# A change to a kernel

A Trainium2 kernel in raw Bass. Each change is traced through the code before it is run; then its result is given, and at the end why.

## The inputs

The reference program's inputs, by name, type and shape:

~~~text
L0_attn_x: float32 [2, 1024, 512]
L0_attn_w_q: float32 [512, 512]
L0_attn_w_k: float32 [512, 512]
L0_attn_w_v: float32 [512, 512]
L0_attn_w_o: float32 [512, 512]
L0_ffn_weight: float32 [512, 512]
L0_ffn_bias: float32 [512]
L0_ffn_ln_gamma: float32 [512]
L0_ffn_ln_beta: float32 [512]
~~~

## The kernel

This version passes the check below.

~~~python
from contextlib import ExitStack
import concourse.bass as bass
from concourse import mybir
F32 = mybir.dt.float32
F16 = mybir.dt.float16
ALU = mybir.AluOpType
ACT = mybir.ActivationFunctionType
AX = mybir.AxisListType
BATCH, T, C, HEADS = 2, 1024, 512, 16
D = C // HEADS
P = 128
TILES = T // P
CC = C // P
HALF = 512
BLOCKS = T // HALF
GH = P // D
GROUPS = HEADS // GH
SETS = 3
LN_EPS = 1e-5
Q_EPS = 1e-5
W_SCALE = 64.0
QK_SCALE = 16.0
CTX_SCALE = 16.0
EXP_SCALE = float(D) ** -0.5 / (QK_SCALE * QK_SCALE)
MAX_SCALE = 2048.0
MASK_ROW = 3 * D
MAX_ROW = MASK_ROW + TILES
ROWS_A = MAX_ROW
ROWS_B = MAX_ROW + 2
STEPS = 48
A_START, B_START = 6, 18
SUM_LAG, PV_LAG = 5, 7
P_PLACES = 3
A_ORDER = [(i, half) for i in range(TILES) for half in range(i // 4 + 1)]
A_UNITS = len(A_ORDER)
B_ORDER = [(half, j) for half in range(BLOCKS) for j in range(4 * half + 4)]
LAST_STEP = STEPS * (GROUPS + 2) + B_START + PV_LAG + 2
O_START = STEPS * (GROUPS + 1) + B_START + 28
DVE_LINKS = 3 * TILES + 2 * HEADS
def macaron(nc, x, w_q, w_k, w_v, w_o, w_f, bias, gamma, beta, cos_t, sin_t, ident_in, ident16_in,
            q_rows, k_rows, spread, out):
    ctx = ExitStack()
    with ctx:
        def sb(name, shape, dt):
            return ctx.enter_context(nc.sbuf_tensor(name, shape, dt))
        def sem(name):
            return ctx.enter_context(nc.semaphore(name))
        xs = sb("xs", [P, TILES, C], F32)
        xh = sb("xh", [P, CC, T], F16)
        xl = sb("xl", [P, CC, T], F16)
        vs = sb("vs", [P, TILES, C], F32)
        ch = sb("ch", [P, GROUPS, T], F16)
        cl = sb("cl", [P, GROUPS, T], F16)
        wh = sb("wh", [P, 4, CC, C], F16)
        wl = sb("wl", [P, 4, CC, C], F16)
        wt = sb("wt", [P, CC, C], F16)
        cos_s = sb("cos_s", [P, T], F32)
        sin_s = sb("sin_s", [P, T], F32)
        qst = sb("qst", [P, SETS, GH, T], F16)
        kst = sb("kst", [P, SETS, GH, T], F16)
        rhl = sb("rhl", [P, 2, 2, HALF], F16)
        t1 = sb("t1", [P, 2, HALF], F32)
        big = sb("big", [P, 32 * 256], F32)
        y = big[:, 0:4096].rearrange("p (b t c) -> p b t c", b=2, t=4)
        f = big[:, 4096:8192].rearrange("p (b c n) -> p b c n", b=BLOCKS, c=CC)
        probs = big[:, 0:6144].rearrange("p (s h n) -> p s h n", s=P_PLACES, h=GH)
        rot = big[:, 6144:7168].rearrange("p (s n) -> p s n", s=2)
        rec = big[:, 7168:7680]
        cf = big[:, 7680:8192]
        fh, fl = xh, xl
        stage = [xs[:, 4:8, :],
                 qst[:, 0, :, :].rearrange("p h t -> p (h t)").bitcast(F32).rearrange("p (a b) -> p a b", a=4),
                 ch[:, :, :].rearrange("p g t -> p (g t)").bitcast(F32).rearrange("p (a b) -> p a b", a=4),
                 cl[:, :, :].rearrange("p g t -> p (g t)").bitcast(F32).rearrange("p (a b) -> p a b", a=4)]
        wf_s = xs[:, 0:4, :]
        wtg = xl[:, 0:2, :].rearrange("p a t -> p (a t)").rearrange("p (a b) -> p a b", a=4)
        biasb = sb("biasb", [P, C], F32)
        ident = sb("ident", [P, P], F32)
        ident16 = sb("ident16", [P, P], F16)
        ones = sb("ones", [P, P], F32)
        gam = sb("gam", [P, CC], F32)
        bet = sb("bet", [P, CC], F32)
        sums = sb("sums", [P, 4], F32)
        stats = sb("stats", [P, TILES, 6], F32)
        mv = sb("mv", [P, TILES, 2], F32)
        var_e = sb("var_e", [P, TILES], F32)
        half_neg = sb("half_neg", [P, TILES], F32)
        rstd = sb("rstd", [P, TILES], F32)
        rmax = sb("rmax", [P, HEADS * A_UNITS], F32)
        mparts = sb("mparts", [P, 2, 2, TILES], F16)
        mrows = sb("mrows", [2 * TILES, 2, P], F16)
        hold = sb("hold", [P, 6], F32)
        bank = [ctx.enter_context(nc.psum_tensor(f"bank{i}", [P, HALF], F32)) for i in range(8)]
        pa = bank[0:3]
        pb = bank[3:5]
        acc = bank[5]
        psum = bank[6]
        pp = bank[7]
        tr = [t[:, :] for t in bank[0:4]]
        pf = [bank[4], bank[6]]
        pv = [bank[5], bank[6]]
        pw = [bank[7], bank[2]] * 2 + [bank[7], bank[5]] * 2
        s_const = sem("s_const")
        s_bias = sem("s_bias")
        s_w = [sem(f"s_w{i}") for i in range(5)]
        s_rows = sem("s_rows")
        s_pool0 = sem("s_pool0")
        s_abs = sem("s_abs")
        s_tot = sem("s_tot")
        s_tern = sem("s_tern")
        s_wh = sem("s_wh")
        s_wl = sem("s_wl")
        s_x = [sem(f"s_x{i}") for i in range(BLOCKS)]
        s_link = sem("s_link")
        s_aggr = sem("s_aggr")
        s_var = sem("s_var")
        s_rstd = sem("s_rstd")
        s_y = sem("s_y")
        s_xb = sem("s_xb")
        s_ytr = sem("s_ytr")
        s_f = sem("s_f")
        s_fl = sem("s_fl")
        s_ffn = sem("s_ffn")
        s_xup = sem("s_xup")
        s_xtr = sem("s_xtr")
        s_xh = sem("s_xh")
        s_xl = sem("s_xl")
        s_v = sem("s_v")
        s_vs = sem("s_vs")
        s_proj = sem("s_proj")
        s_rot = sem("s_rot")
        s_spread = [sem(f"s_spread{i}") for i in range(2)]
        s_rope = sem("s_rope")
        s_rh = sem("s_rh")
        s_rl = sem("s_rl")
        s_stack = [sem(f"s_stack{i}") for i in range(4)]
        s_qa = sem("s_qa")
        s_max = sem("s_max")
        s_mp = sem("s_mp")
        s_mtr = sem("s_mtr")
        s_mrows = sem("s_mrows")
        s_mdma = [sem(f"s_mdma{i}") for i in range(GH)]
        s_qb = sem("s_qb")
        s_eb = sem("s_eb")
        s_sum = sem("s_sum")
        s_pv = sem("s_pv")
        s_ln = sem("s_ln")
        s_rec = sem("s_rec")
        s_cf = sem("s_cf")
        s_ch = sem("s_ch")
        s_cl = sem("s_cl")
        s_o = sem("s_o")
        s_oup = sem("s_oup")
        s_out = sem("s_out")
        STORED = 16 * TILES
        block = ctx.enter_context(nc.Block())
        def proj_unit(k, lag=0):
            g, r = divmod(k - lag, STEPS)
            if 0 <= g < GROUPS and r % A_UNITS < 6:
                return g, r // A_UNITS, r % A_UNITS
        def proj_after(k, lag):
            u = proj_unit(k, lag)
            return u[:2] if u and u[2] == 5 else None
        def v_unit(k, lag=0):
            g, r = divmod(k - lag, STEPS)
            if 0 <= g < BLOCKS and r % A_UNITS >= 6:
                return 4 * g + r // A_UNITS, r % A_UNITS - 6
        def o_unit(k, lag=0):
            r, i = divmod(k - lag - O_START, 6)
            if 0 <= r < 4:
                return r, i
        def a_unit(k):
            g, r = divmod(k - A_START, STEPS)
            if 1 <= g <= GROUPS:
                return g - 1, r // A_UNITS, *A_ORDER[r % A_UNITS]
        def max_head(k, lag):
            t = a_unit(k - lag)
            return t[:2] if t and t[2:] == A_ORDER[-1] else None
        def b_unit(k):
            g, r = divmod(k - B_START, STEPS)
            if 2 <= g < GROUPS + 2:
                half, j = B_ORDER[r // GH]
                q0 = max(half * HALF, j * P)
                return g - 2, r // GH, r % GH, half, j, q0, (half + 1) * HALF - q0
        def pv_step(k, lag):
            t = b_unit(k - lag)
            return (t[0], t[1], *t[3:]) if t and t[2] == 0 else None
        def ctx_half(k, lag=1):
            s = pv_step(k - lag, PV_LAG)
            return (s[0], s[2]) if s and s[3] == 4 * s[2] + 3 else None
        @block.sync
        def _(sp):
            sp.dma_start(wf_s, w_f.rearrange("(a p) o -> p a o", p=P)).then_inc(s_w[4], 16)
            sp.sem_inc(s_o, 1)
            sp.sem_inc(s_out, 16)
            with sp.Fori(0, BATCH) as b:
                sp.wait_ge(s_o, b * TILES + 1)
                for bl in range(BLOCKS):
                    sp.dma_start(vs[:, 4 * bl:4 * bl + 4, :],
                                 x[bass.ds(b, 1), bl * HALF:(bl + 1) * HALF, :].rearrange("b (t p) c -> p (b t) c", p=P)
                                 ).then_inc(s_x[bl], 16)
                for k in range(LAST_STEP):
                    if u := proj_after(k, 6):
                        g, m = u
                        n = 4 * g + m
                        sp.wait_ge(s_rl, b * 16 + n + 1)
                        if n >= 2:
                            g2, m2 = divmod(n - 2, 4)
                            sp.wait_ge(s_stack[m2], (b * GROUPS + g2 + 1) * 16)
                        low, again = (slice(0, 3, 2), 1) if m % 2 else (slice(0, 2), 2)
                        sp.dma_start(spread[n % 2, low].rearrange("a p t -> p a t"), rhl[:, n % 2, :, :]
                                     ).then_inc(s_spread[n % 2], 16)
                        sp.dma_start(spread[n % 2, again], rhl[:, n % 2, 0, :]).then_inc(s_spread[n % 2], 16)
                    if u := proj_after(k, 9):
                        g, m = u
                        n = 4 * g + m
                        dst, cols = (kst if m % 2 else qst), slice(m // 2 * HALF, (m // 2 + 1) * HALF)
                        sp.wait_ge(s_spread[n % 2], (b * 8 + n // 2 + 1) * 32)
                        if g >= SETS:
                            sp.wait_ge(s_qb, b * STEPS * GROUPS + STEPS * (g - SETS + 1))
                        sp.dma_start(dst[0:MASK_ROW, g % SETS, :, cols],
                                     spread[n % 2].rearrange("a (d h) t -> (a d) h t", h=GH)).then_inc(s_stack[m], 16)
                    if e := max_head(k, 6):
                        g, h = e
                        n = GH * g + h
                        sp.wait_ge(s_mrows, b * 16 + n + 1)
                        sp.dma_start(qst[MAX_ROW:ROWS_B, g % SETS, h, :], mrows[:, n % 2, :]).then_inc(s_mdma[h], 16)
        @block.gpsimd
        def _(pool):
            pool.memset(ones[:, :], 1.0).then_inc(s_pool0, 1)
            pool.memset(half_neg[:, :], -0.5).then_inc(s_pool0, 1)
            pool.wait_ge(s_pool0, 2)
            pool.wait_ge(s_bias, 16)
            pool.tensor_scalar(biasb[:, :], biasb[:, :], 0.5, None, ALU.mult).then_inc(s_pool0, 1)
            pool.wait_ge(s_pool0, 3)
            with pool.Fori(0, BATCH) as b:
                def rstd_of(bl, i):
                    cols = slice(4 * bl, 4 * bl + 4)
                    pool.wait_ge(s_var, b * 6 + i + 1)
                    pool.tensor_tensor(rstd[:, cols], var_e[:, cols], half_neg[:, cols], ALU.pow).then_inc(s_rstd, 1)
                def add_bias(bl, n, rows):
                    pool.wait_ge(s_y, b * 24 + n)
                    for r in range(4 * bl, 4 * bl + 4):
                        pool.tensor_tensor(xs[:, r, :], rows[:, r, :], biasb[:, :], ALU.add).then_inc(s_xb, 1)
                rstd_of(0, 0)
                rstd_of(1, 1)
                pool.wait_ge(s_out, b * STORED + 16)
                add_bias(0, 4, vs)
                add_bias(1, 8, vs)
                rstd_of(0, 2)
                rstd_of(1, 3)
                for k in range(LAST_STEP):
                    if u := proj_after(k, 2):
                        n = 4 * u[0] + u[1]
                        pool.wait_ge(s_rot, b * 16 + n + 1)
                        pool.tensor_tensor(t1[:, n % 2, :], t1[:, n % 2, :], rot[:, n % 2, :], ALU.add).then_inc(s_rope, 1)
                    if u := proj_after(k, 5):
                        n = 4 * u[0] + u[1]
                        pool.wait_ge(s_rh, b * 16 + n + 1)
                        pool.tensor_tensor(rhl[:, n % 2, 1, :], t1[:, n % 2, :], rhl[:, n % 2, 0, :], ALU.subtract
                                           ).then_inc(s_rl, 1)
                    if c := ctx_half(k, 5):
                        g, half = c
                        cols = slice(half * HALF, (half + 1) * HALF)
                        pool.wait_ge(s_ch, b * 8 + 2 * g + half + 1)
                        pool.tensor_tensor(cl[:, g, cols], cf, ch[:, g, cols], ALU.subtract).then_inc(s_cl, 1)
                for bl in range(BLOCKS):
                    rstd_of(bl, 4 + bl)
                    add_bias(bl, 20 + 4 * bl, xs)
                pool.wait_ge(s_xup, b * 16 + 16)
        @block.scalar
        def _(act):
            nc.scalar.preload_act_table_set("natural_log_exp_and_others")
            for i, w in enumerate((w_q, w_k, w_v, w_o)):
                act.dma_start(stage[i], w.rearrange("(a p) o -> p a o", p=P)).then_inc(s_w[i], 16)
            act.dma_start(biasb[:, :], bias.broadcast_to([P, C])).then_inc(s_bias, 16)
            act.dma_start(ident[:, :], ident_in).then_inc(s_const, 16)
            act.dma_start(ident16[:, :], ident16_in).then_inc(s_const, 16)
            act.dma_start(gam[:, :], gamma).then_inc(s_const, 16)
            act.dma_start(bet[:, :], beta).then_inc(s_const, 16)
            act.dma_start(cos_s[:, :], cos_t).then_inc(s_const, 16)
            act.dma_start(sin_s[:, :], sin_t).then_inc(s_const, 16)
            for i in range(4):
                act.wait_ge(s_w[i], 16)
                nc.scalar.activation(wh[:, i, :, :], stage[i], ACT.Copy, scale=W_SCALE).then_inc(s_wh, 1)
            act.wait_ge(s_wl, 2)
            for stack, first, last, rows in ((qst, MASK_ROW, MAX_ROW, q_rows), (kst, MASK_ROW, ROWS_B, k_rows)):
                act.dma_start(stack[first:last, :, :, :].rearrange("r s h t -> r (s h) t"),
                              rows.rearrange("r (a t) -> r a t", a=1).broadcast_to([last - first, SETS * GH, T])
                              ).then_inc(s_rows, 16)
            with act.Fori(0, BATCH) as b:
                def scale_shift(n_t):
                    bl = n_t // CC % 2
                    cols = slice(bl * HALF, (bl + 1) * HALF)
                    for cc in range(CC):
                        act.wait_ge(s_ytr, b * 16 + n_t + cc + 1)
                        nc.scalar.activation(fh[:, cc, cols], tr[cc], ACT.Identity, bias=bet[:, cc:cc + 1],
                                             scale=gam[:, cc:cc + 1])
                        nc.scalar.activation(f[:, bl, cc, :], tr[cc], ACT.Identity, bias=bet[:, cc:cc + 1],
                                             scale=gam[:, cc:cc + 1]).then_inc(s_f, 1)
                def x_high(bl):
                    for cc in range(CC):
                        act.wait_ge(s_xtr, b * 8 + CC * bl + cc + 1)
                        nc.scalar.activation(xh[:, cc, bl * HALF:(bl + 1) * HALF], tr[cc], ACT.Copy).then_inc(s_xh, 1)
                act.wait_ge(s_const, 16 * 6)
                scale_shift(0)
                scale_shift(CC)
                x_high(0)
                x_high(1)
                for k in range(LAST_STEP):
                    if (v := v_unit(k, 1)) and v[1] == 5:
                        r = v[0]
                        act.wait_ge(s_v, b * TILES + r + 1)
                        nc.scalar.activation(vs[:, r, :], pv[r % 2][:, :], ACT.Copy, scale=1.0 / W_SCALE).then_inc(s_vs, 1)
                    if t := b_unit(k):
                        g, st, h, half, j, q0, n = t
                        u = STEPS * g + GH * st + h
                        act.wait_ge(s_qb, b * 192 + u + 1)
                        if 12 * g + st >= P_PLACES:
                            act.wait_ge(s_pv, b * 48 + 12 * g + st + 1 - P_PLACES)
                        nc.scalar.activation(probs[:, st % P_PLACES, h, 0:n], pb[u % 2][:, 0:n], ACT.Exp,
                                             scale=EXP_SCALE).then_inc(s_eb, 1)
                    if u := proj_after(k, 4):
                        n = 4 * u[0] + u[1]
                        act.wait_ge(s_rope, b * 16 + n + 1)
                        if n >= 2:
                            act.wait_ge(s_spread[n % 2], (b * 8 + n // 2) * 32)
                        nc.scalar.activation(rhl[:, n % 2, 0, :], t1[:, n % 2, :], ACT.Copy).then_inc(s_rh, 1)
                    if c := ctx_half(k, 0):
                        n = 2 * c[0] + c[1]
                        act.wait_ge(s_sum, b * 48 + 12 * c[0] + 4 + 8 * c[1])
                        if n:
                            act.wait_ge(s_cf, b * 8 + n)
                        nc.scalar.activation(rec, psum[:, :], ACT.Ln).then_inc(s_ln, 1)
                        act.wait_ge(s_ln, b * 8 + n + 1)
                        nc.scalar.activation(rec, rec, ACT.Exp, scale=-1.0).then_inc(s_rec, 1)
                    if c := ctx_half(k, 4):
                        g, half = c
                        act.wait_ge(s_cf, b * 8 + 2 * g + half + 1)
                        nc.scalar.activation(ch[:, g, half * HALF:(half + 1) * HALF], cf, ACT.Copy).then_inc(s_ch, 1)
                scale_shift(2 * CC)
                scale_shift(3 * CC)
                for r in range(TILES):
                    act.wait_ge(s_xup, b * 16 + TILES + r + 1)
                    act.dma_start(out[bass.ds(b, 1), r * P:(r + 1) * P, :].rearrange("b p c -> p (b c)"), xs[:, r, :]).then_inc(s_out, 16)
            act.wait_ge(s_out, BATCH * STORED + 16)
        @block.vector
        def _(dve):
            dve.wait_ge(s_w[4], 16)
            nc.vector.tensor_reduce(sums[:, 0:1], wf_s, AX.XY, ALU.add, apply_absolute_value=True).then_inc(s_abs, 1)
            dve.wait_ge(s_tot, 1)
            nc.vector.tensor_scalar(sums[:, 1:2], pp[:, 0:1], 1.0 / (C * C), Q_EPS, ALU.mult, ALU.add).then_inc(s_abs, 1)
            dve.wait_ge(s_abs, 2)
            nc.vector.tensor_scalar(sums[:, 2:3], sums[:, 1:2], 0.5, None, ALU.mult).then_inc(s_abs, 1)
            nc.vector.tensor_scalar(sums[:, 3:4], sums[:, 1:2], -0.5, None, ALU.mult).then_inc(s_abs, 1)
            dve.wait_ge(s_abs, 4)
            nc.vector.tensor_scalar(wtg, wf_s, sums[:, 2:3], None, ALU.is_gt).then_inc(s_abs, 1)
            dve.wait_ge(s_abs, 5)
            nc.vector.scalar_tensor_tensor(wt[:, :, :], wf_s, sums[:, 3:4], wtg, ALU.is_lt, ALU.subtract).then_inc(s_tern, 1)
            for i in range(4):
                dve.wait_ge(s_wh, i + 1)
                nc.vector.scalar_tensor_tensor(wl[:, i, :, :], stage[i], W_SCALE, wh[:, i, :, :],
                                               ALU.mult, ALU.subtract).then_inc(s_wl, 1)
            with dve.Fori(0, BATCH) as b:
                links = [0]
                def link(ins):
                    links[0] += 1
                    ins.then_inc(s_link, 1)
                    dve.wait_ge(s_link, b * DVE_LINKS + links[0])
                def statistics(bl, n, mul, add, rows=xs):
                    for r in range(4 * bl, 4 * bl + 4):
                        last = nc.vector.bn_stats(stats[:, r, :], rows[:, r, :])
                        last = last.then_inc(s_link, 1)
                        links[0] += 1
                    dve.wait_ge(s_link, b * DVE_LINKS + links[0])
                    nc.vector.memset(hold[:, n - 1:n], 0.0)
                    for r in range(4 * bl, 4 * bl + 4):
                        nc.vector.bn_aggr(mv[:, r, :], stats[:, r, :]).then_inc(s_aggr, 1)
                    dve.wait_ge(s_aggr, b * 24 + 4 * n)
                    cols = slice(4 * bl, 4 * bl + 4)
                    nc.vector.tensor_scalar(var_e[:, cols], mv[:, cols, 1], mul, add, ALU.mult, ALU.add).then_inc(s_var, 1)
                def normalize(bl, n, n_tr, rows=xs):
                    dve.wait_ge(s_rstd, b * 6 + n)
                    if n_tr:
                        dve.wait_ge(*n_tr)
                    for r in range(4 * bl, 4 * bl + 4):
                        nc.vector.tensor_scalar(y[:, bl, r % 4, :], rows[:, r, :], mv[:, r, 0:1], rstd[:, r:r + 1],
                                                ALU.subtract, ALU.mult).then_inc(s_y, 1)
                def f_low(n):
                    bl = n // CC % 2
                    cols = slice(bl * HALF, (bl + 1) * HALF)
                    for cc in range(CC):
                        dve.wait_ge(s_f, b * 16 + n + cc + 1)
                        nc.vector.tensor_tensor(fl[:, cc, cols], f[:, bl, cc, :], fh[:, cc, cols], ALU.subtract
                                                ).then_inc(s_fl, 1)
                def ffn_update(bl, n):
                    for i, r in enumerate(range(4 * bl, 4 * bl + 4)):
                        dve.wait_ge(s_ffn, b * 16 + n + i + 1)
                        dve.wait_ge(s_xb, b * 16 + n + i + 1)
                        nc.vector.scalar_tensor_tensor(xs[:, r, :], pf[r % 2][:, :], -0.5, xs[:, r, :],
                                                       ALU.mult, ALU.add).then_inc(s_xup, 1)
                def attention_update(r):
                    dve.wait_ge(s_o, b * TILES + r + 2)
                    nc.vector.scalar_tensor_tensor(xs[:, r, :], pw[r][:, :], 1.0 / (CTX_SCALE * W_SCALE),
                                                   xs[:, r, :], ALU.mult, ALU.add).then_inc(s_oup, 1)
                TWICE = (1 + LN_EPS, LN_EPS * LN_EPS)
                for bl in range(BLOCKS):
                    dve.wait_ge(s_x[bl], b * 16 + 16)
                    statistics(bl, 1 + bl, *TWICE, vs)
                for bl in range(BLOCKS):
                    normalize(bl, 1 + bl, None, vs)
                for bl in range(BLOCKS):
                    f_low(4 * bl)
                for bl in range(BLOCKS):
                    ffn_update(bl, 4 * bl)
                    dve.wait_ge(s_xup, b * 16 + 4 * bl + 4)
                    statistics(bl, 3 + bl, 1.0, LN_EPS)
                for bl in range(BLOCKS):
                    normalize(bl, 3 + bl, (s_ytr, b * 16 + 4 * bl + 4))
                for bl in range(BLOCKS):
                    for cc in range(CC):
                        n = CC * bl + cc
                        dve.wait_ge(s_xh, b * 8 + n + 1)
                        cols = slice(bl * HALF, (bl + 1) * HALF)
                        nc.vector.tensor_tensor(xl[:, cc, cols], tr[cc], xh[:, cc, cols], ALU.subtract).then_inc(s_xl, 1)
                for k in range(LAST_STEP):
                    if t := a_unit(k):
                        g, h, i, half = t
                        u = STEPS * g + k - A_START - STEPS * (g + 1)
                        at = A_UNITS * (GH * g + h) + i + 4 * half
                        dve.wait_ge(s_qa, b * 192 + u + 1)
                        n = min(HALF, (i + 1) * P - half * HALF)
                        nc.vector.tensor_reduce(rmax[:, at:at + 1], pa[u % 3][:, 0:n], AX.X, ALU.max,
                                                negate=True).then_inc(s_max, 1)
                    if u := proj_after(k, 1):
                        n = 4 * u[0] + u[1]
                        cols = slice(u[1] // 2 * HALF, (u[1] // 2 + 1) * HALF)
                        dve.wait_ge(s_proj, b * 16 + n + 1)
                        if n >= 2:
                            dve.wait_ge(s_rl, b * 16 + n - 1)
                        nc.vector.tensor_tensor(t1[:, n % 2, :], pp[:, :], cos_s[:, cols], ALU.mult)
                        H2 = P // 2
                        nc.vector.tensor_tensor(rot[0:H2, n % 2, :], pp[H2:P, :], sin_s[H2:P, cols], ALU.mult)
                        nc.vector.tensor_tensor(rot[H2:P, n % 2, :], pp[0:H2, :], sin_s[0:H2, cols], ALU.mult
                                                ).then_inc(s_rot, 1)
                    if (o := o_unit(k, 1)) and o[1] == 5:
                        attention_update(o[0])
                    if e := max_head(k, 1):
                        n = GH * e[0] + e[1]
                        s, at = n % 2, A_UNITS * n
                        dve.wait_ge(s_max, b * 192 + A_UNITS * (n + 1))
                        if n >= 2:
                            dve.wait_ge(s_mtr, b * 16 + n - 1)
                        link(nc.vector.tensor_tensor(rmax[:, at + 4:at + 8], rmax[:, at + 4:at + 8],
                                                     rmax[:, at + 8:at + 12], ALU.min))
                        link(nc.vector.tensor_scalar(mparts[:, s, 0, :], rmax[:, at:at + 8], 1.0 / MAX_SCALE, None, ALU.mult))
                        nc.vector.scalar_tensor_tensor(mparts[:, s, 1, :], rmax[:, at:at + 8], 1.0 / MAX_SCALE,
                                                       mparts[:, s, 0, :], ALU.mult, ALU.subtract).then_inc(s_mp, 1)
                    if e := max_head(k, 5):
                        n = GH * e[0] + e[1]
                        dve.wait_ge(s_mtr, b * 16 + n + 1)
                        if n >= 2:
                            g2, h2 = divmod(n - 2, GH)
                            dve.wait_ge(s_mdma[h2], (b * GROUPS + g2 + 1) * 16)
                        nc.vector.tensor_copy(mrows[:, n % 2, :], pp[0:2 * TILES, 0:P // 2].bitcast(F16)).then_inc(s_mrows, 1)
                    if c := ctx_half(k, 2):
                        n = 2 * c[0] + c[1]
                        dve.wait_ge(s_rec, b * 8 + n + 1)
                        dve.wait_ge(s_pv, b * 48 + 12 * c[0] + 4 + 8 * c[1])
                        if n:
                            dve.wait_ge(s_cl, b * 8 + n)
                        nc.vector.scalar_tensor_tensor(cf, acc[:, :], CTX_SCALE, rec, ALU.mult, ALU.mult).then_inc(s_cf, 1)
                dve.wait_ge(s_oup, b * TILES + 4)
                statistics(0, 5, *TWICE)
                normalize(0, 5, None)
                attention_update(4)
                attention_update(5)
                attention_update(6)
                f_low(8)
                attention_update(7)
                dve.wait_ge(s_oup, b * TILES + TILES)
                statistics(1, 6, *TWICE)
                normalize(1, 6, None)
                ffn_update(0, 8)
                f_low(12)
                ffn_update(1, 12)
                assert links[0] == DVE_LINKS, links
        @block.tensor
        def _(pe):
            pe.wait_ge(s_pool0, 1)
            pe.wait_ge(s_abs, 1)
            nc.tensor.matmul(pp[:, 0:1], ones[:, :], sums[:, 0:1], start=True, stop=True).then_inc(s_tot, 1)
            pe.wait_ge(s_const, 16 * 6)
            pe.wait_ge(s_tern, 1)
            pe.wait_ge(s_wl, 4)
            pe.wait_ge(s_rows, 32)
            with pe.Fori(0, BATCH) as b:
                def y_chunks(bl, s_done):
                    for cc in range(CC):
                        for r in range(4):
                            last = nc.tensor.transpose(tr[cc][:, r * P:(r + 1) * P], y[:, bl, r, cc * P:(cc + 1) * P],
                                                       ident[:, :])
                        last.then_inc(s_done, 1)
                def ffn_products(bl, n):
                    pe.wait_ge(s_fl, b * 16 + n + CC)
                    for i in range(4):
                        if n + i >= 2:
                            pe.wait_ge(s_xup, b * 16 + n + i - 1)
                        for a, part in enumerate((fh, fl)):
                            for cc in range(CC):
                                last = nc.tensor.matmul(pf[i % 2][:, :], part[:, cc, (4 * bl + i) * P:(4 * bl + i + 1) * P], wt[:, cc, :],
                                                        start=(a == 0 and cc == 0), stop=(a == 1 and cc == CC - 1))
                        last.then_inc(s_ffn, 1)
                def output_products(r, ns):
                    for n in ns:
                        a, g = divmod(n, GROUPS)
                        last = nc.tensor.matmul(pw[r][:, :], (ch, cl)[PASSES[a][0]][:, g, r * P:(r + 1) * P],
                                                (wh, wl)[PASSES[a][1]][:, 3, g, :], start=(n == 0), stop=(n == 3 * GROUPS - 1))
                    if ns[-1] == 3 * GROUPS - 1:
                        last.then_inc(s_o, 1)
                PASSES = [(0, 0), (1, 0), (0, 1)]
                pe.wait_ge(s_y, b * 24 + 4)
                y_chunks(0, s_ytr)
                pe.wait_ge(s_y, b * 24 + 8)
                pe.wait_ge(s_f, b * 16 + 4)
                y_chunks(1, s_ytr)
                ffn_products(0, 0)
                ffn_products(1, 4)
                for bl in range(BLOCKS):
                    pe.wait_ge(s_y, b * 24 + 12 + 4 * bl)
                    if bl:
                        pe.wait_ge(s_xl, b * 8 + 4)
                    else:
                        pe.wait_ge(s_f, b * 16 + 8)
                    y_chunks(bl, s_xtr)
                xp, wp = (xh, xl), (wh, wl)
                evacuated = 0
                transposed = 0
                for k in range(LAST_STEP):
                    if t := b_unit(k):
                        g, st, h, half, j, q0, n = t
                        u = STEPS * g + GH * st + h
                        if st == 0:
                            pe.wait_ge(s_mdma[h], (b * GROUPS + g + 1) * 16)
                        if u >= 2:
                            pe.wait_ge(s_eb, b * 192 + u - 1)
                        nc.tensor.matmul(pb[u % 2][:, 0:n], kst[0:ROWS_B, g % SETS, h, j * P:(j + 1) * P],
                                         qst[0:ROWS_B, g % SETS, h, q0:q0 + n], start=True, stop=True).then_inc(s_qb, 1)
                    if t := a_unit(k):
                        g, h, i, half = t
                        u = STEPS * g + k - A_START - STEPS * (g + 1)
                        if h == 0:
                            for m in range(2 + 2 * (i // 4)):
                                pe.wait_ge(s_stack[m], (b * GROUPS + g + 1) * 16)
                        if u >= 3:
                            pe.wait_ge(s_max, b * 192 + u - 2)
                        n = min(HALF, (i + 1) * P - half * HALF)
                        nc.tensor.matmul(pa[u % 3][:, 0:n], qst[0:ROWS_A, g % SETS, h, i * P:(i + 1) * P],
                                         kst[0:ROWS_A, g % SETS, h, half * HALF:half * HALF + n],
                                         start=True, stop=True).then_inc(s_qa, 1)
                    if u := proj_unit(k):
                        g, m, i = u
                        if i == 0:
                            if g == 0:
                                pe.wait_ge(s_xl, b * 8 + 4 * (m // 2) + 4)
                            if evacuated:
                                pe.wait_ge(s_rot, b * 16 + evacuated)
                            if transposed:
                                pe.wait_ge(s_mrows, b * 16 + transposed)
                        for n in (2 * i, 2 * i + 1):
                            a, cc = divmod(n, CC)
                            xw, ww = PASSES[a]
                            last = nc.tensor.matmul(pp[:, :], wp[ww][:, m % 2, cc, g * P:(g + 1) * P],
                                                    xp[xw][:, cc, m // 2 * HALF:(m // 2 + 1) * HALF],
                                                    start=(n == 0), stop=(n == 3 * CC - 1))
                        if i == 5:
                            last.then_inc(s_proj, 1)
                            evacuated += 1
                    if o := o_unit(k):
                        r, i = o
                        if i == 0 and r == 0:
                            pe.wait_ge(s_mrows, b * 16 + 16)
                            pe.wait_ge(s_max, b * 192 + 192)
                            pe.wait_ge(s_cl, b * 8 + 7)
                        if i == 0 and r >= 2:
                            pe.wait_ge(s_oup, b * TILES + r - 1)
                        output_products(r, (2 * i, 2 * i + 1))
                    if v := v_unit(k):
                        r, i = v
                        if i == 0:
                            if r == 0:
                                pe.wait_ge(s_xup, b * 16 + 8)
                            if r >= 2:
                                pe.wait_ge(s_vs, b * TILES + r - 1)
                            if r >= 4:
                                pe.wait_ge(s_xl, b * 8 + 8)
                        for n in (2 * i, 2 * i + 1):
                            a, cc = divmod(n, CC)
                            last = nc.tensor.matmul(pv[r % 2][:, :], xp[PASSES[a][0]][:, cc, r * P:(r + 1) * P],
                                                    wp[PASSES[a][1]][:, 2, cc, :], start=(n == 0), stop=(n == 3 * CC - 1))
                        if i == 5:
                            last.then_inc(s_v, 1)
                    if e := max_head(k, 4):
                        n = GH * e[0] + e[1]
                        if evacuated:
                            pe.wait_ge(s_rot, b * 16 + evacuated)
                        pe.wait_ge(s_mp, b * 16 + n + 1)
                        if transposed:
                            pe.wait_ge(s_mrows, b * 16 + transposed)
                        nc.tensor.transpose(pp[0:2 * TILES, 0:P // 2].bitcast(F16),
                                            mparts[:, n % 2, :, :].rearrange("p a t -> p (a t)"),
                                            ident16[:, :]).then_inc(s_mtr, 1)
                        transposed += 1
                    if t := pv_step(k, SUM_LAG):
                        g, st, half, j, q0, n = t
                        pe.wait_ge(s_eb, b * 192 + STEPS * g + GH * (st + 1))
                        if st == 0 and g == 0:
                            pe.wait_ge(s_vs, b * TILES + TILES)
                        if j == 0 and (g or half):
                            pe.wait_ge(s_ln, b * 8 + 2 * g + half)
                        for h in range(GH):
                            last = nc.tensor.matmul(psum[h * D:(h + 1) * D, q0 - half * HALF:HALF], ones[:, 0:D],
                                                    probs[:, st % P_PLACES, h, 0:n], start=(j == 0), stop=(j == 4 * half + 3),
                                                    skip_group_check=True)
                        last.then_inc(s_sum, 1)
                    if t := pv_step(k, PV_LAG):
                        g, st, half, j, q0, n = t
                        if j == 0 and (g or half):
                            pe.wait_ge(s_cf, b * 8 + 2 * g + half)
                        for h in range(GH):
                            last = nc.tensor.matmul(acc[h * D:(h + 1) * D, q0 - half * HALF:HALF],
                                                    vs[:, j, (GH * g + h) * D:(GH * g + h + 1) * D],
                                                    probs[:, st % P_PLACES, h, 0:n], start=(j == 0), stop=(j == 4 * half + 3),
                                                    skip_group_check=True)
                        last.then_inc(s_pv, 1)
                pe.wait_ge(s_cl, b * 8 + 8)
                for r in range(4, TILES):
                    pe.wait_ge(s_oup, b * TILES + r - 1)
                    output_products(r, range(3 * GROUPS))
                    if r == 5:
                        pe.wait_ge(s_y, b * 24 + 20)
                        y_chunks(0, s_ytr)
                ffn_products(0, 8)
                pe.wait_ge(s_y, b * 24 + 24)
                pe.wait_ge(s_f, b * 16 + 12)
                y_chunks(1, s_ytr)
                ffn_products(1, 12)
                pe.wait_ge(s_xup, b * 16 + 16)
_INS = ["L0_attn_x", "L0_attn_w_q", "L0_attn_w_k", "L0_attn_w_v", "L0_attn_w_o", "L0_ffn_weight",
        "L0_ffn_bias", "L0_ffn_ln_gamma", "L0_ffn_ln_beta"]
def _constants():
    import numpy as np
    inv = (np.float32(1.0) / np.power(np.float32(10000.0), np.arange(0, D, 2, dtype=np.float32) / np.float32(D))).astype(np.float32)
    freqs = np.outer(np.arange(T, dtype=np.float32), inv).astype(np.float32)
    unit = QK_SCALE / W_SCALE
    pair = np.arange(P) % (P // 2) // GH
    cos = (np.cos(freqs).astype(np.float32)[:, pair].T * np.float32(unit)).astype(np.float32)
    sign = np.where(np.arange(P) < P // 2, 1.0, -1.0).astype(np.float32)[:, None]
    sin = (np.sin(freqs).astype(np.float32)[:, pair].T * sign * np.float32(unit)).astype(np.float32)
    tok = np.arange(T)
    own = np.arange(TILES)[:, None] == tok[None, :] // P
    late = (tok % P >= 64)[None, :]
    q_rows = np.where(own & ~late, 32768.0, 0.0).astype(np.float16)
    k_rows = np.concatenate([np.where(own & late, -32768.0, 0.0), np.full((2, T), MAX_SCALE)]).astype(np.float16)
    return {"cos_t": np.ascontiguousarray(cos), "sin_t": np.ascontiguousarray(sin),
            "ident": np.eye(P, dtype=np.float32), "ident16": np.eye(P, dtype=np.float16),
            "q_rows": q_rows, "k_rows": k_rows}
def _by_halves(w):
    return w.reshape(GROUPS, GH, 2, D // 2, C).transpose(0, 2, 3, 1, 4).reshape(C, C)
def kernel(**inputs):
    import numpy as _np
    import concourse.bacc as _bacc
    from concourse import mybir as _mybir
    from concourse.bass_utils import run_bass_kernel_spmd as _run
    nc = _bacc.Bacc("TRN2", target_bir_lowering=False, num_devices=1)
    nc.disable_value_cache = True
    arrays, args = {}, []
    named = [(n, _np.asarray(inputs[n])) for n in _INS]
    named = [(n, _by_halves(a) if n[-3:] in ("w_q", "w_k") else a) for n, a in named]
    named = [(n, _np.ascontiguousarray(a.T if "_w" in n else a.reshape(CC, P).T if "_ln_" in n else a.reshape(1, C)
                                       if "_bias" in n else a)) for n, a in named] + list(_constants().items())
    for name, a in named:
        arrays[f"in_{name}_dram"] = a
        args.append(nc.dram_tensor(f"in_{name}_dram", a.shape, _mybir.dt.from_np(a.dtype), kind="ExternalInput").ap())
    out = nc.dram_tensor("out_0_dram", (BATCH, T, C), F32, kind="ExternalOutput").ap()
    spread = nc.dram_tensor("spread", (2, 3, P, HALF), F16, kind="Internal").ap()
    macaron(nc, *args, spread, out)
    r = _run(nc, [arrays], core_ids=[0])
    return r.results[0]["out_0_dram"]
~~~

## The check

Each version is built for the chip and then run in the instruction-level simulator with its race detector on. The run must end, and the outputs must be finite and agree with the reference within bounds. A version can fail by a data race, a semaphore race, a deadlock, NaN or inf, wrong values, a read of memory that it has not written, or a refusal by the build. The simulator fills memory that was never written with NaN and refuses most reads of bytes that still belong to an earlier tile.

## Change 1, to the kernel above

~~~diff
--- before.py
+++ after.py
@@ -128,7 +128,9 @@
         s_v = sem("s_v")
         s_vs = sem("s_vs")
         s_proj = sem("s_proj")
+        s_cos = sem("s_cos")
         s_rot = sem("s_rot")
+        s_sin = sem("s_sin")
         s_spread = [sem(f"s_spread{i}") for i in range(2)]
         s_rope = sem("s_rope")
         s_rh = sem("s_rh")
@@ -200,7 +202,7 @@
                                  x[bass.ds(b, 1), bl * HALF:(bl + 1) * HALF, :].rearrange("b (t p) c -> p (b t) c", p=P)
                                  ).then_inc(s_x[bl], 16)
                 for k in range(LAST_STEP):
-                    if u := proj_after(k, 6):
+                    if u := proj_after(k, 8):
                         g, m = u
                         n = 4 * g + m
                         sp.wait_ge(s_rl, b * 16 + n + 1)
@@ -211,7 +213,7 @@
                         sp.dma_start(spread[n % 2, low].rearrange("a p t -> p a t"), rhl[:, n % 2, :, :]
                                      ).then_inc(s_spread[n % 2], 16)
                         sp.dma_start(spread[n % 2, again], rhl[:, n % 2, 0, :]).then_inc(s_spread[n % 2], 16)
-                    if u := proj_after(k, 9):
+                    if u := proj_after(k, 11):
                         g, m = u
                         n = 4 * g + m
                         dst, cols = (kst if m % 2 else qst), slice(m // 2 * HALF, (m // 2 + 1) * HALF)
@@ -220,7 +222,7 @@
                             sp.wait_ge(s_qb, b * STEPS * GROUPS + STEPS * (g - SETS + 1))
                         sp.dma_start(dst[0:MASK_ROW, g % SETS, :, cols],
                                      spread[n % 2].rearrange("a (d h) t -> (a d) h t", h=GH)).then_inc(s_stack[m], 16)
-                    if e := max_head(k, 6):
+                    if e := max_head(k, 7):
                         g, h = e
                         n = GH * g + h
                         sp.wait_ge(s_mrows, b * 16 + n + 1)
@@ -252,9 +254,13 @@
                 for k in range(LAST_STEP):
                     if u := proj_after(k, 2):
                         n = 4 * u[0] + u[1]
+                        cols = slice(u[1] // 2 * HALF, (u[1] // 2 + 1) * HALF)
                         pool.wait_ge(s_rot, b * 16 + n + 1)
+                        pool.tensor_tensor(rot[:, n % 2, :], rot[:, n % 2, :], sin_s[:, cols], ALU.mult).then_inc(s_sin, 1)
+                        pool.wait_ge(s_cos, b * 16 + n + 1)
+                        pool.wait_ge(s_sin, b * 16 + n + 1)
                         pool.tensor_tensor(t1[:, n % 2, :], t1[:, n % 2, :], rot[:, n % 2, :], ALU.add).then_inc(s_rope, 1)
-                    if u := proj_after(k, 5):
+                    if u := proj_after(k, 7):
                         n = 4 * u[0] + u[1]
                         pool.wait_ge(s_rh, b * 16 + n + 1)
                         pool.tensor_tensor(rhl[:, n % 2, 1, :], t1[:, n % 2, :], rhl[:, n % 2, 0, :], ALU.subtract
@@ -320,7 +326,22 @@
                             act.wait_ge(s_pv, b * 48 + 12 * g + st + 1 - P_PLACES)
                         nc.scalar.activation(probs[:, st % P_PLACES, h, 0:n], pb[u % 2][:, 0:n], ACT.Exp,
                                              scale=EXP_SCALE).then_inc(s_eb, 1)
-                    if u := proj_after(k, 4):
+                    if e := max_head(k, 6):
+                        n = GH * e[0] + e[1]
+                        act.wait_ge(s_mtr, b * 16 + n + 1)
+                        if n >= 2:
+                            g2, h2 = divmod(n - 2, GH)
+                            act.wait_ge(s_mdma[h2], (b * GROUPS + g2 + 1) * 16)
+                        nc.scalar.activation(mrows[:, n % 2, :], pp[0:2 * TILES, 0:P // 2].bitcast(F16), ACT.Copy).then_inc(s_mrows, 1)
+                    if u := proj_after(k, 1):
+                        n = 4 * u[0] + u[1]
+                        act.wait_ge(s_proj, b * 16 + n + 1)
+                        if n >= 2:
+                            act.wait_ge(s_rope, b * 16 + n - 1)
+                        H2 = P // 2
+                        nc.scalar.activation(rot[0:H2, n % 2, :], pp[H2:P, :], ACT.Copy)
+                        nc.scalar.activation(rot[H2:P, n % 2, :], pp[0:H2, :], ACT.Copy).then_inc(s_rot, 1)
+                    if u := proj_after(k, 5):
                         n = 4 * u[0] + u[1]
                         act.wait_ge(s_rope, b * 16 + n + 1)
                         if n >= 2:
@@ -438,11 +459,7 @@
                         dve.wait_ge(s_proj, b * 16 + n + 1)
                         if n >= 2:
                             dve.wait_ge(s_rl, b * 16 + n - 1)
-                        nc.vector.tensor_tensor(t1[:, n % 2, :], pp[:, :], cos_s[:, cols], ALU.mult)
-                        H2 = P // 2
-                        nc.vector.tensor_tensor(rot[0:H2, n % 2, :], pp[H2:P, :], sin_s[H2:P, cols], ALU.mult)
-                        nc.vector.tensor_tensor(rot[H2:P, n % 2, :], pp[0:H2, :], sin_s[0:H2, cols], ALU.mult
-                                                ).then_inc(s_rot, 1)
+                        nc.vector.tensor_tensor(t1[:, n % 2, :], pp[:, :], cos_s[:, cols], ALU.mult).then_inc(s_cos, 1)
                     if (o := o_unit(k, 1)) and o[1] == 5:
                         attention_update(o[0])
                     if e := max_head(k, 1):
@@ -456,13 +473,6 @@
                         link(nc.vector.tensor_scalar(mparts[:, s, 0, :], rmax[:, at:at + 8], 1.0 / MAX_SCALE, None, ALU.mult))
                         nc.vector.scalar_tensor_tensor(mparts[:, s, 1, :], rmax[:, at:at + 8], 1.0 / MAX_SCALE,
                                                        mparts[:, s, 0, :], ALU.mult, ALU.subtract).then_inc(s_mp, 1)
-                    if e := max_head(k, 5):
-                        n = GH * e[0] + e[1]
-                        dve.wait_ge(s_mtr, b * 16 + n + 1)
-                        if n >= 2:
-                            g2, h2 = divmod(n - 2, GH)
-                            dve.wait_ge(s_mdma[h2], (b * GROUPS + g2 + 1) * 16)
-                        nc.vector.tensor_copy(mrows[:, n % 2, :], pp[0:2 * TILES, 0:P // 2].bitcast(F16)).then_inc(s_mrows, 1)
                     if c := ctx_half(k, 2):
                         n = 2 * c[0] + c[1]
                         dve.wait_ge(s_rec, b * 8 + n + 1)
@@ -564,6 +574,7 @@
                             if g == 0:
                                 pe.wait_ge(s_xl, b * 8 + 4 * (m // 2) + 4)
                             if evacuated:
+                                pe.wait_ge(s_cos, b * 16 + evacuated)
                                 pe.wait_ge(s_rot, b * 16 + evacuated)
                             if transposed:
                                 pe.wait_ge(s_mrows, b * 16 + transposed)
@@ -600,9 +611,10 @@
                                                     wp[PASSES[a][1]][:, 2, cc, :], start=(n == 0), stop=(n == 3 * CC - 1))
                         if i == 5:
                             last.then_inc(s_v, 1)
-                    if e := max_head(k, 4):
+                    if e := max_head(k, 5):
                         n = GH * e[0] + e[1]
                         if evacuated:
+                            pe.wait_ge(s_cos, b * 16 + evacuated)
                             pe.wait_ge(s_rot, b * 16 + evacuated)
                         pe.wait_ge(s_mp, b * 16 + n + 1)
                         if transposed:
@@ -655,7 +667,7 @@
     unit = QK_SCALE / W_SCALE
     pair = np.arange(P) % (P // 2) // GH
     cos = (np.cos(freqs).astype(np.float32)[:, pair].T * np.float32(unit)).astype(np.float32)
-    sign = np.where(np.arange(P) < P // 2, 1.0, -1.0).astype(np.float32)[:, None]
+    sign = np.where(np.arange(P) < P // 2, -1.0, 1.0).astype(np.float32)[:, None]
     sin = (np.sin(freqs).astype(np.float32)[:, pair].T * sign * np.float32(unit)).astype(np.float32)
     tok = np.arange(T)
     own = np.arange(TILES)[:, None] == tok[None, :] // P
~~~

### Trace

1. The diff, in order.
 - New semaphores `s_cos` and `s_sin`.
 - SP: spread writes move from lag 6 to 8, stack loads from 9 to 11, the maximum-row DMA from 6 to 7.
 - Pool: multiplies `rot` by `sin_s` in place, waits on `s_cos` and `s_sin`, then adds; the low part moves from lag 5 to 7.
 - ACT: takes the `mrows` copy at `max_head(k, 6)`; copies the swapped halves of `pp` to `rot` at lag 1; the high part moves from lag 4 to 5.
 - DVE: keeps only the cosine product of `pp`, which increments `s_cos`; loses the two sine products and the `mrows` copy.
 - PE: waits on `s_cos` beside `s_rot` in two places; the transpose moves from lag 4 to 5.
 - Host: the sign of `sin_t` is flipped.

2. Is the rotation still right? Before, rows 0:64 of `rot` took `pp[64:128]` times `sin_s[64:128]`, whose sign was -1. Now rows 0:64 hold `pp[64:128]` and are multiplied by `sin_s[0:64]`, whose new sign is -1. `pair` has period 64, so the magnitudes match. The other half gets +1 in both versions. Values agree.

3. Who fills `sin_s` before Pool reads it? Pool has no wait on `s_const`. It does wait on `s_rot`, and ACT executed `act.wait_ge(s_const, 16 * 6)` before its first copy. That chain closes it. The Pool product and the sum are separated by `s_sin >= b*16+n+1`, and only the product increments it.

4. Reuse of `rot` and `t1`. For n=2, ACT waits for `s_rope >= b*16+1`, so the sum for n=0 has read slot 0. For n=15 it waits for 14 in the batch, which covers n=13. DVE writes `t1` for n=2 after `s_rl >= 1`, so the low part for n=0 is finished, and that followed `s_rh`. Pool adds only after `s_cos >= n+1`. At the start, `rot` overlays `f[:,1]`. Its last DVE reader, `f_low(4)`, precedes `s_xl`, on which PE waits before the projection that yields `s_proj`. At the batch end ACT rewrites `f`, having waited for `s_rope` of n=15. Closed.

5. `mrows` and `mparts`. ACT waits for `s_mtr >= n+1` and, from n=2, for the DMA of n-2. For n=2, `divmod(0, 4)` gives `s_mdma[0] >= 16` in batch 0. In batch 1, n=0 and 1 follow PE's waits on `s_mdma` of group 3 and the ACT waits on its `s_qb` results. DVE still waits for `s_mtr >= n-1` before it refills `mparts`. The removed copy was not a `link`, so `DVE_LINKS` = 24+32 = 56 still holds. The fp16 read from PSUM is element aligned, which ScalarE may do, and the destination is SBUF.

6. Can the moved lags deadlock? Projections and A heads both end at k ≡ 5 mod 12. In that period DVE and ACT read `pp` at 6, Pool multiplies at 7, PE transposes at 10, ACT makes the high part at 10 and `mrows` at 11. PE starts the next projection at 0, where it needs `mrows`. SP sends the maximum rows at 0, spread at 1 and stack at 4. Pool makes the low part at 0.
 - First A unit of group 0: k=54 needs `s_stack[0]` and `[1]`; the last stack DMA, m=3, is issued at 41+11=52.
 - Middle: g=3, m=0 has its stack DMA at 149+11=160, waiting for `s_qb >= 48`. The B units of group 0 end at 96+18+47=161. PE needs nothing from SP's step 160 to reach 161, since the maximum-row DMA at 156 is earlier.
 - Last head: end 245, transpose 250, ACT 251, SP 252, before B of group 3 needs head 3 at 261. `LAST_STEP` is 315 and the last `ctx_half` action is 309+5=314.
 No cycle appears.

7. Context halves among the moved work: they start at k ≡ 1 or 9. ACT forms `rec` there, DVE `cf` at 3 or 11, ACT `ch` at 5 or 1, Pool `cl` at 6 or 2. Each producer's step precedes its consumer's, and none waits on a moved line of a later step.

8. Is every PE overwrite of `pp` held back? A projection waits at i=0 for `s_cos` and `s_rot` up to `evacuated`, and for `s_mrows` up to `transposed`. The transpose waits for the same. Before `pw[0]`, `bank[7]`, PE waits for `s_mrows` 16, and its last transpose waited for 16 of both others. Write against read is closed.

9. Two readers of `pp` are left. At lag 1 DVE runs `dve.wait_ge(s_proj, b * 16 + n + 1)` and then `nc.vector.tensor_tensor(t1[:, n % 2, :], pp[:, :], cos_s[:, cols], ALU.mult)`. At the same lag ACT runs `act.wait_ge(s_proj, b * 16 + n + 1)` and then copies `pp[H2:P, :]` and `pp[0:H2, :]`. Does something order them? For n=0, both are released by `s_proj` = 1. ACT's other wait, `s_rope`, begins at n=2 and concerns n-2. DVE's other wait, `s_rl`, also concerns n-2. Neither engine waits for the other's `s_cos` or `s_rot` of the same n; only Pool and PE do. The same holds at n=7 and n=15 (counts 8 and 16).

10. Does read beside read matter? Both touch `bank[7]`, and the two ACT copies together cover all four quadrants, as does the DVE read. The Trainium skill's PSUM page says that ScalarE and VectorE may not access the same bank and quadrant at once, reads against reads included, and that hardware raises a collision and gives readers wrong data instead of stalling. Elsewhere the kernel keeps such reads apart: `x_high` reads `tr[cc]` and DVE follows on `s_xh`; `scale_shift` lets ACT make both `fh` and `f`, so DVE reads SBUF. Here the separation is gone and the overlap is likely on the first projection.

11. Forecast: arithmetic, buffer reuse and progress hold up. The fault met first should be the unordered ACT and DVE reads of `pp` in `bank[7]` after `s_proj` = 1, reported as a PSUM bank conflict. The remaining doubt is whether the detector counts two reads as a conflict.

Verdict before the run: it fails with a data race (chance of passing: 23 in 100).

### Result

The version failed with a data race.

~~~text
PsumBankConflict: PSUM bank conflict (core 0): Activation READ(bank7) and the earlier DVE READ(bank7) both use PSUM bank 7, partitions 64-95, and nothing orders them: the earlier instruction is DVE instruction #91 and engine Activation is only synchronized with DVE instructions through #86.
Prior Instruction I-4552 : DVE TensorTensor wait:S[s_proj]>=R[DVE_tmp_4549] out=[dt.float32@t1_set:[[1024, 128], [1, 512]]] in=[dt.float32@bank7_set:[[512, 128], [1, 512]], dt.float32@cos_s_set:[[1024, 128], [1, 512]]] op=AluOpType.mult  update:S[s_cos]++1
Current Instruction I-1194 : ACT Activation wait:S[s_proj]>=R[Activation_tmp_1191] out=[dt.float32@big_set+6144:[[8192, 64], [1, 512]]] in=[dt.float32@bank7_set+32768:[[512, 64], [1, 512]], 0, 1, 0] func=ActivationFunctionType.Copy 
~~~

## Trying a fix

Step 9 found this: DVE #91 (I-4552) is the `s_cos` product, and ACT I-1194 is the copy of `pp[H2:P, :]`, whose first quadrant is partitions 64-95 of bank 7. ACT knows DVE only through #86. It must wait for this n's `s_cos`, which already implies `s_proj`.

~~~diff
--- before.py
+++ after.py
@@ -336,5 +336,5 @@
                     if u := proj_after(k, 1):
                         n = 4 * u[0] + u[1]
-                        act.wait_ge(s_proj, b * 16 + n + 1)
+                        act.wait_ge(s_cos, b * 16 + n + 1)
                         if n >= 2:
                             act.wait_ge(s_rope, b * 16 + n - 1)
~~~

Every swapped copy now follows DVE's read of the same projection, and PE already holds its next write for both counts. The `mrows` read follows PE's transpose, which waits for `s_cos` too. DVE reaches that product on earlier ACT work only, such as the low part of n-2, so no cycle should form. The remaining risk is a later fault that the early stop hid, perhaps in ACT's fp16 copy. Chance of passing: 85 in 100.

The patched version passed the check.

The pass confirms the order and that it closes no cycle; the patched version was not run on a chip. It cures the fault and gives up the overlap of the two reads of `pp`. The cause's "It must wait" is too strong: DVE could wait for ACT's `s_rot` instead. The forecast counts "the low part of n-2" as ACT work; Pool makes it, after `s_rh`.

## Why change 1 failed

The Trainium skill's PSUM page decides it: ScalarE and VectorE must not use one bank and quadrant at once, reads included. Before the change, only DVE read projections from `pp`, in queue order.

A chip would be harmed whenever the reads overlap: the page measured status 1004 and mostly wrong read data. The failing version was not run on a chip.

The trace in hindsight. The forecast was right. Steps 9 and 10 decided it, and both hold. Recounts agree: `DVE_LINKS` is 24+32 = 56, the first A unit falls at k=54 after the stack DMA at 52, and the last context action is at 314 of 315 steps. The result settles the doubt in step 11: the detector does count two unordered reads. The pass of the patched version also supports the closings in steps 2 to 8 as far as the simulator checks them.

To carry over. When a change makes two engines access one PSUM bank in the same quadrant, check that a wait orders the two accesses against each other, even where both are reads: waiting on the same producer's semaphore does not do so.
